# A change to a kernel

A Trainium2 kernel in raw Bass. Each change is traced through the code before it is run; then its result is given, and at the end why.

## The inputs

From the reference program:

~~~python
kernel_name = 'mk_gnn_preln_d2_gnn_r32_1cb998'
~~~

The reference program's inputs, by name, type and shape:

~~~text
x: float32 [50000, 64]
src: int32 [50000]
dst: int32 [50000]
edge_attr_16: float32 [50000, 16]
edge_weight: float32 [50000]
L1_gnn_W_att1: float32 [144, 144]
L1_gnn_b_att1: float32 [144]
L1_gnn_W_att2: float32 [1, 144]
L1_gnn_b_att2: float32 [1]
L1_gnn_W_lin: float32 [64, 64]
L1_gnn_b_lin: float32 [64]
L1_gnn_W_ih: float32 [192, 64]
L1_gnn_b_ih: float32 [192]
L1_gnn_W_hh: float32 [192, 64]
L1_gnn_b_hh: float32 [192]
~~~

## The kernel

This version passes the check below. Parts that the changes do not touch are left out, as marked.

~~~python
from contextlib import ExitStack
# ... lines 2 to 7 stand in the diff
ACT = mybir.ActivationFunctionType
AX = mybir.AxisListType
P = 128
N = 50000
E = 50000
D = 64
# ... lines 14 to 19 stand in the diff
IT = NB // 2
FULL = N // J
REST = N - FULL * J
ROW_FIX = NP
ROW_ZERO = NP + P
ROWS = NP + 2 * P
PAD_KEY = 60000
OOB = 1000000.0
BIG = 1.0e30
TINY = 2.0 ** -116
# ... lines 30 to 33 left out
def build(nc, x, src, dst, edge_attr, edge_weight, W_att1, b_att1, W_att2, b_att2, W_lin, b_lin,
          W_ih, b_ih, W_hh, b_hh, out):
    with ExitStack() as ctx:
        def sb(name, shape, dt=F32):
            return ctx.enter_context(nc.sbuf_tensor(name, shape, dt))
        def sem(name):
# ... lines 40 to 46 stand in the diff
        t_sorted = dram("t_sorted", [SORT, 1], I32)
        t_edge = dram("t_edge", [NP, ED + 1])
        t_xh = dram("t_xh", [NP, P])
        t_h2 = dram("t_h2", [NP, D])
        t_last = dram("t_last", [1, J * D])
        def rows(t):
            return t[0:NP, :].rearrange("(p j) f -> p (j f)", j=J)
# ... lines 54 to 60 stand in the diff
        end_d = sb("end_d", [P, J])
        dinv = sb("dinv", [P, J])
# ... lines 63 to 75 stand in the diff
        tile_a = sb("tile_a", [P, J + 2])
        tile_b = sb("tile_b", [P, J + 2])
        tile_c = sb("tile_c", [P, J + 2])
        tile_d = sb("tile_d", [P, J + 2])
        rstd = w_e
        shift = m_all
        work = sb("work", [P, 6 * 512])
        sx = [work[:, k * 512:(k + 1) * 512] for k in range(2)]
        kx = work[:, 1024:1536].bitcast(I32)
# ... lines 85 to 96 stand in the diff
        sst = [sb(f"sst{h}", [P, B], I32) for h in range(2)]
        ea7 = [work[:, 1792 + h * B * ED:1792 + (h + 1) * B * ED] for h in range(2)]
        eaT = [work[0:B * ED, 2016 + h * P:2016 + (h + 1) * P] for h in range(2)]
        ftS = [work[:, h * B * P:(h + 1) * B * P] for h in range(2)]
# ... lines 101 to 107 stand in the diff
        R = [sb(f"R{h}", [P, B * (D + 1)]) for h in range(2)]
        O = [sb(f"O{h}", [P, B * (D + 2)]) for h in range(2)]
# ... lines 110 to 113 left out
        row1 = sb("row1", [1, 3 * (P + 1)])
        row2 = sb("row2", [1, 2 * P])
        cT = sb("cT", [D + 1, P])
        co = sb("co", [D + 1, P + 1])
        fixr = sb("fixr", [P, D + 1])
        cbc = sb("cbc", [P, D + 1])
# ... lines 120 to 132 left out
        brow = O2[1][0:1, :]
        nrow = O2[0][0:1, 0:5 * D]
        rowt = O[0][0:1, 3 * D:3 * D + H1]
        hrow = O[0][0:1, 0:3 * D]
        rhs_n = sb("rhs_n", [P, 5 * D])
# ... lines 138 to 158 stand in the diff
        fix_ready = [sem(f"fix_ready{k}") for k in range(4)]
        fix_stored = [sem(f"fix_stored{k}") for k in range(4)]
        w_step = sem("w_step")
        w_copied = sem("w_copied")
        w_bias = sem("w_bias")
# ... lines 164 to 166 left out
        rhs_zero, e_placed = sem("rhs_zero"), sem("e_placed")
# ... lines 168 to 174 stand in the diff
            def __init__(self, name):
# ... lines 176 to 202 left out
        C_C, C_IN, C_DEND, C_G0S, C_CS, C_NBC, C_NBG, C_MCI, C_MCO, C_ME, C_X0, C_X1, C_T0, C_T1, C_T2, C_T3, C_E0 = range(17)
        def col(k):
            return cols[:, k:k + 1]
        def at(tile, b, w=1, n=B):
            return tile[:, bass.ds(b * (n * w), n * w)]
# ... lines 208 to 223 left out
        def attention_loop(engine, step):
            for s in range(4):
                step(s, s, True, s > 0)
            with engine.Fori(1, NB // 4) as t:
# ... lines 228 to 234 stand in the diff
            def load(tile, c0, src_flat, w, s):
                for a, b in ((0, 112), (112, FULL)):
                    sp.dma_start(tile[a:b, c0:c0 + J * w],
                                 src_flat[a * J * w:b * J * w].rearrange("(p j) -> p j", j=J * w)).then_inc(s, 16)
# ... lines 239 to 260 stand in the diff
                sp.dma_start(wcat[0:b - a, k, D:P], W_att1[a:b, D + ED:H1]).then_inc(ld_w, 16)
                sp.dma_start(wea[0:b - a, k, :], W_att1[a:b, D:D + ED]).then_inc(ld_w, 16)
            for k, (a, b) in enumerate(((0, P), (P, 3 * D))):
                sp.dma_start(wih[0:b - a, k, :], W_ih[a:b, :]).then_inc(ld_w, 16)
                sp.dma_start(whh[0:b - a, k, :], W_hh[a:b, :]).then_inc(ld_w, 16)
            sp.dma_start(wlin[:, D:P], W_lin).then_inc(ld_w, 16)
            sp.dma_start(bcol[:, :], b_lin.rearrange("(p a) -> p a", a=1)).then_inc(ld_w, 16)
            for t, c, v, n in ((brow, 0, b_ih, 3 * D), (brow, 3 * D, b_hh, 3 * D), (brow, 6 * D, b_lin, D),
# ... lines 269 to 274 stand in the diff
            sp.dma_start(rows(t_edge), edge_s[:, :]).then_inc(edge_stored, 16)
            sp.wait_ge(sort_done, 1)
            flat = t_sorted.rearrange("n a -> (n a)")
            sp.dma_start(flat.rearrange("(p j) -> p j", j=512), sx[0][:, :].bitcast(I32)).then_inc(ld_sorted, 16)
            sp.wait_ge(ld_sorted, 16)
            sp.dma_start(key_s[:, 1:J + 1], flat[SORT0:].rearrange("(p j) -> p j", j=J)).then_inc(ld_sorted, 16)
            sp.dma_start(key_s[1:P, 0:1], t_sorted[SORT0 + J - 1:SORT - 1:J, :], allow_slow_non_contiguous=True).then_inc(ld_sorted, 16)
            sp.dma_start(key_s[0:P - 1, J + 1:J + 2], t_sorted[SORT0 + J:SORT:J, :], allow_slow_non_contiguous=True).then_inc(ld_sorted, 16)
            sp.wait_ge(w_copied, 3)
# ... lines 284 to 292 stand in the diff
                    sp.wait_ge(tw_h, 14 * t + 7 * h + 7)
                    sp.sem_inc(order_sp, 1)
                    sp.wait_ge(tw_p, 2 * t + h + 1)
                    sp.sem_inc(order_sp, 1)
                    sp.dma_start(at(h_rows, 2 * t + h, D + 2), O[h][:, :]).then_inc(tw_s[h], 16)
                    sp.wait_ge(tw_x, 2 * t + h + 1)
                    sp.sem_inc(order_sp, 1)
                    sp.dma_start(at(xa_rows, 2 * t + h, D), O2[h][:, :]).then_inc(tw_s[h], 16)
# ... lines 301 to 340 left out
        def _(pool):
# ... lines 342 to 345 left out
            def scatter(table, src_ap, idx, bound, s):
                pool.indirect_dma_start(out=table, out_offset=bass.IndirectOffsetOnAxis(ap=idx, axis=0), in_=src_ap,
# ... lines 348 to 373 stand in the diff
                    for h in range(2):
                        pool.wait_ge(ed_staged, b0 + 2 * t + h + 1)
                        pool.sem_inc(order, 1)
# ... lines 377 to 390 stand in the diff
                s = SW[k]
                w = D + 2 if k == 0 else D
                if k:
                    for h in range(2):
                        pool.wait_ge(SW[k - 1].s[h], 16 * IT)
                    pool.wait_ge(fix_stored[k - 1], 16)
                with pool.Fori(0, IT) as t:
                    for h in range(2):
                        pool.wait_ge(s.staged, 2 * t + h + 1)
                        pool.sem_inc(order, 1)
                        for i in range(B):
                            if k == 0:
# ... lines 403 to 409 stand in the diff
            with pool.Fori(0, IT) as t:
                for h in range(2):
                    pool.wait_ge(nu_staged, 2 * t + h + 1)
                    pool.sem_inc(order, 1)
                    for i in range(B):
                        gather(G[h][:, D * i:D * i + D], t_u[2], st[h][:, i:i + 1], ROWS - 1, nu_g[h])
            for h in range(2):
                pool.wait_ge(nu_s[h], 80 * IT)
# ... lines 418 to 449 left out
        def _(act):
            S = nc.scalar
# ... lines 452 to 467 stand in the diff
            S.copy(w1e[:, :], psH[1][0:ED, 0:H1]).then_inc(w_copied, 1)
            S.copy(whhT[:, :], psH[2][0:D, 0:3 * D]).then_inc(w_copied, 1)
            S.copy(rhs_n[0:D, 0:3 * D], psE[0:D, 0:3 * D]).then_inc(w_copied, 1)
            act.wait_ge(w_step, 2)
            S.copy(rhs_n[D:P, 0:2 * D], psH[0][D:P, 0:2 * D]).then_inc(w_copied, 1)
# ... lines 473 to 478 stand in the diff
                    act.wait_ge(tw_s[h], 32 * t)
                    for i in range(B):
                        c = (2 * t + h) * B + i
                        S.activation(O[h][:, i * (D + 2):i * (D + 2) + D], big[:, bass.ds(c * D, D)], ACT.Relu,
                                     bias=shift[:, bass.ds(c, 1)], scale=rstd[:, bass.ds(c, 1)]).then_inc(tw_h, 1)
            def edge_part(k):
                b0, n = ED_PARTS[k]
                for h in range(2):
                    S.copy(st[h][:, 0:B], perm_i[:, (b0 + h) * B:(b0 + h + 1) * B]).then_inc(ed_staged, 1)
                def take(b, h, more):
                    act.wait_ge(ed_g[h], 8 * B * (b + 2 - h))
                    S.copy(at(edge_s, b, ED + 1), G[h][:, 0:B * (ED + 1)]).then_inc(ed_c, 1)
                    if more:
                        act.wait_ge(ed_c, b + 1)
                        S.copy(st[h][:, 0:B], at(perm_i, b + 2)).then_inc(ed_staged, 1)
                with act.Fori(0, n - 1) as t:
                    for h in range(2):
                        take(b0 + 2 * t + h, h, True)
                for h in range(2):
                    take(b0 + 2 * n - 2 + h, h, False)
            for k in range(3):
                s = SW[k]
                lst = src_i if k == 0 else row_i
# ... lines 502 to 509 stand in the diff
                S.copy(st[1][:, 0:B], lst[:, B:2 * B]).then_inc(s.staged, 1)
                act.sem_inc(s.x, 14)
                with act.Fori(0, IT) as t:
                    for h in range(2):
                        b = 2 * t + h
                        if k == 0:
                            act.wait_ge(sw_small, 4 * b + 1)
                            S.activation(q7[h][1][:, :], q7[h][0][:, :], ACT.Sqrt).then_inc(sw_sq, 1)
                            act.wait_ge(sw_w, b + 1)
                            for i in range(B):
                                c = b * B + i
                                S.activation(big[:, bass.ds(c * D, D)], G[h][:, w * i:w * i + D], ACT.Copy,
                                             scale=w_e[:, bass.ds(c, 1)]).then_inc(s.v, 1)
                        act.wait_ge(s.v, 7 * b + 7)
                        act.wait_ge(s.g[h], 16 * B * (t + 1))
                        S.copy(st[h][:, 0:B], at(lst, b + 2)).then_inc(s.staged, 1)
                        act.wait_ge(s.s[h], 16 * t)
                        for i in range(B):
                            c = b * B + i
                            act.wait_ge(s.r, 7 * b + i + 2)
# ... lines 530 to 536 stand in the diff
            with act.Fori(0, IT) as t:
                for h in range(2):
# ... lines 539 to 541 left out
                    S.copy(st[h][:, 0:B], at(node_i, b + 2)).then_inc(nu_staged, 1)
                    act.wait_ge(nu_d, 16 * b + 14)
                    S.activation(q7[h][5][:, :], q7[h][4][:, :], ACT.Sqrt).then_inc(nu_q, 1)
# ... lines 545 to 556 left out
            def messages(b, k):
                h, w = k % 2, D + 1
                act.wait_ge(gr_den, b + 1)
                for i in range(B):
                    S.activation(G4[k][:, i * 3 * D + 2 * D:(i + 1) * 3 * D], R[h][:, i * w:i * w + D], ACT.Copy,
                                 scale=q7[h][2][:, i:i + 1]).then_inc(gr_u, 1)
# ... lines 563 to 610 left out
            act.wait_ge(sq_ask, 4)
            S.activation(gates[0][:, 0, 0:2 * D], gates[0][:, 0, 0:2 * D], ACT.Sigmoid).then_inc(sq_given, 1)
            act.wait_ge(sq_ask, 5)
            S.activation(gates[0][:, 0, 2 * D:3 * D], gates[0][:, 0, 2 * D:3 * D], ACT.Tanh).then_inc(sq_given, 1)
        @block.tensor
        def _(pe):
            T = nc.tensor
            turn = [0]
# ... lines 619 to 637 stand in the diff
            T.transpose(psH[0][:, P:H1], wcat[0:H1 - P, 1, :], ident[0:H1 - P, 0:H1 - P])
            T.transpose(psH[1][0:ED, 0:P], wea[:, 0, :], ident[:, :])
            T.transpose(psH[1][0:ED, P:H1], wea[0:H1 - P, 1, :], ident[0:H1 - P, 0:H1 - P])
            T.transpose(psH[2][0:D, 0:P], whh[:, 0, :], ident[:, :])
            T.transpose(psH[2][0:D, P:3 * D], whh[0:D, 1, :], ident[0:D, 0:D])
            T.transpose(psE[0:D, 0:P], wih[:, 0, :], ident[:, :])
            T.transpose(psE[0:D, P:3 * D], wih[0:D, 1, :], ident[0:D, 0:D]).then_inc(w_step, 1)
            pe.wait_ge(w_copied, 5)
# ... lines 646 to 651 stand in the diff
                asked()
                T.transpose(psC[:, P:P + D], co[0:D, 0:P], ident[0:D, 0:D]).then_inc(given, 1)
            pe.wait_ge(w_copied, 9)
            pe.wait_ge(e_placed, 16 * B)
            def layer_one(b, k):
# ... lines 657 to 660 left out
                for i in range(B):
                    mm = T.transpose(psT[i // 4][:, (i % 4) * P:(i % 4 + 1) * P], G4[k][:, i * 3 * D + D:(i + 1) * 3 * D],
# ... lines 663 to 675 left out
            def gru_products(b, k):
                pe.wait_ge(gr_u, 7 * b + 7)
                pe.wait_ge(at_c, 3 * b + 3)
                for i in range(B):
                    mm = T.transpose(psT[i // 4][:, (i % 4) * P:(i % 4 + 1) * P], G4[k][:, i * 3 * D + D:(i + 1) * 3 * D],
# ... lines 681 to 711 left out
        def _(dve):
# ... lines 713 to 715 left out
            def link(ins):
                steps[0] += 1
                ins.then_inc(dv, 1)
                dve.wait_ge(dv, steps[0])
            def exchange():
                turn[0] += 1
# ... lines 722 to 734 stand in the diff
            v.memset(rhs_e[:, :], 0.0).then_inc(rhs_zero, 1)
            for lst in (row_i, srcs_i, dsts_i, perm_i, scat_i):
# ... lines 737 to 739 left out
            dve.sem_inc(pads, 1)
            def runs(key, end):
                link(v.tensor_tensor(ta, key[:, 1:J + 1], key[:, 0:J], ALU.not_equal))
                link(v.tensor_tensor(tb, key[:, 1:J + 1], key[:, 2:J + 2], ALU.not_equal))
                link(v.tensor_copy(tc[:, 1:J], ta[:, 1:J]))
                link(v.memset(tc[:, 0:1], 0.0))
# ... lines 746 to 789 stand in the diff
            link(v.tensor_scalar(u1, u0, 16, None, ALU.logical_shift_left))
            link(v.tensor_tensor(u0, u1, lin, ALU.bitwise_or))
            link(v.tensor_scalar(mask[:, :], lin, 1, None, ALU.logical_shift_right))
# ... lines 793 to 808 left out
            def swap():
# ... lines 810 to 814 left out
                link(v.tensor_copy(sx[1 - k][:, :], psC[:, :]))
                cur[0] ^= 1
                swaps[0] += 1
# ... lines 818 to 823 stand in the diff
                        compare(bit - 9 if bit >= 9 else bit)
# ... lines 825 to 830 left out
            if cur[0]:
# ... lines 832 to 843 stand in the diff
            runs(key_s, end_s[:, :])
            link(v.tensor_scalar(start_s[:, :], ta, -BIG, None, ALU.mult))
            link(v.tensor_scalar(col(C_G0S), ta[:, 0:1], -1.0, 1.0, ALU.mult, ALU.add))
# ... lines 847 to 852 left out
            link(v.scalar_tensor_tensor(out=ta, in0=end_s[:, :], scalar=1.0, in1=key_s[:, 1:J + 1], op0=ALU.mult,
                                        op1=ALU.mult, accum_out=col(C_X0)))
            link(v.scalar_tensor_tensor(out=ta, in0=end_s[:, :], scalar=1.0, in1=end_s[:, :], op0=ALU.mult,
# ... lines 856 to 867 stand in the diff
                between(v.tensor_tensor(q, s6[:, :, 2], s6[:, :, 5], ALU.add))
# ... lines 869 to 871 left out
            norm(stats.rearrange("p (j w) -> p j w", w=6), ta, tb, tc, tb, link)
            dve.sem_inc(sq_ask, 1)
# ... lines 874 to 918 stand in the diff
                if k == 1:
                    dve.wait_ge(zeroed, 48)
                if k:
                    dve.wait_ge(SW[k - 1].x, 14 + J)
                else:
                    dve.wait_ge(tw_x, NB)
                v.memset(R[1][:, (B - 1) * D:B * D], 0.0).then_inc(s.r, 1)
# ... lines 926 to 974 left out
                link(v.scalar_tensor_tensor(out=fixr[:, 0:D], in0=psC[:, P:P + D], scalar=keep_d[:, 0:1], in1=F[:, 0:D],
                                            op0=ALU.mult, op1=ALU.add))
# ... lines 977 to 983 stand in the diff
            def defaults(b, h):
# ... lines 985 to 1030 left out
            def scores(b, k):
                h = k % 2
                for i in range(B):
                    if i % 3 == 0:
                        dve.wait_ge(at_h, 7 * b + min(i + 3, B))
                    v.scalar_tensor_tensor(out=hh[h][i], in0=psH[i // 3][:, (i % 3) * H1:(i % 3 + 1) * H1],
                                           scalar=0.0, in1=w2bc[:, :], op0=ALU.max, op1=ALU.mult,
                                           accum_out=score[h][:, i:i + 1]).then_inc(at_sc, 1)
# ... lines 1039 to 1187 left out
~~~

## The check

Each version is built for the chip and then run in the instruction-level simulator with its race detector on. The run must end, and the outputs must be finite and agree with the reference within bounds. A version can fail by a data race, a semaphore race, a deadlock, NaN or inf, wrong values, a read of memory that it has not written, or a refusal by the build. The simulator fills memory that was never written with NaN and refuses most reads of bytes that still belong to an earlier tile.

## Change 1, to the kernel above

~~~diff
--- before.py
+++ after.py
@@ -2,6 +2,7 @@
 import concourse.bass as bass
 from concourse import mybir
 F32 = mybir.dt.float32
+BF16 = mybir.dt.bfloat16
 I32 = mybir.dt.int32
 U32 = mybir.dt.uint32
 ALU = mybir.AluOpType
@@ -14,6 +15,7 @@
 ED = 16
 H1 = 2 * D + ED
 J = 392
+MID = J // 2
 NP = P * J
 B = 7
 NB = J // B
@@ -40,7 +42,6 @@
             return ctx.enter_context(nc.semaphore(name))
         def dram(name, shape, dt=F32):
             return nc.dram_tensor(name, shape, dt, kind="Internal").ap()
-        t_place = dram("t_place", [NP, 2])
         t_h = dram("t_h", [NP, D + 2])
         t_xa = dram("t_xa", [NP, D])
         t_u = [dram(f"t_u{k}", [ROWS, D]) for k in range(3)]
@@ -54,7 +55,6 @@
         big = sb("big", [P, J * D])
         edge_s = sb("edge_s", [P, J * (ED + 1)])
         key_d = sb("key_d", [P, J + 2], I32)
-        key_s = key_d
         src_i = sb("src_i", [P, J + 2 * B], I32)
         ew = sb("ew", [P, J])
         keep_d = sb("keep_d", [P, J])
@@ -63,13 +63,14 @@
         w_e = sb("w_e", [P, J])
         row_i = sb("row_i", [P, J + 2 * B], I32)
         place_v = sb("place_v", [P, J * 2])
-        node_v = place_v
+        key_s = place_v[:, 0:J + 2].bitcast(I32)
         node_i = src_i
         start_s = sb("start_s", [P, J])
         end_s = sb("end_s", [P, J])
         srcs_i = sb("srcs_i", [P, J + 2 * B], I32)
         dsts_i = sb("dsts_i", [P, J + 2 * B], I32)
-        place_i = dsts_i
+        p_e = dsts_i[:, 0:J].bitcast(F32)
+        j_e = row_i[:, 0:J].bitcast(F32)
         perm_i = sb("perm_i", [P, J + 2 * B], I32)
         scat_i = sb("scat_i", [P, J + 2 * B], I32)
         m_all = sb("m_all", [P, 1 + J])
@@ -85,12 +86,11 @@
         mask = work[:, 1536:2048].bitcast(U32)
         gray = work[:, 2048:2560].bitcast(U32)
         lin_i = work[:, 2560:3072].bitcast(U32)
-        stats = edge_s[:, 0:6 * J]
+        stats = work[:, 0:6 * J]
         ident = sb("ident", [P, P])
         ones = sb("ones", [P, P])
         cols = sb("cols", [P, 40])
-        pos = m_all[:, 0:J]
-        fixrow = sb("fixrow", [P, 1])
+        iota_b = tile_d[:, :].bitcast(BF16)[:, 0:J]
         fix_i = sb("fix_i", [P, 1], I32)
         fix_idx = sb("fix_idx", [P, 1], I32)
         st = [sb(f"st{h}", [P, 2 * B], I32) for h in range(2)]
@@ -101,7 +101,6 @@
         q14 = [sb(f"q14_{h}", [P, 2 * B]) for h in range(2)]
         e14 = [sb(f"e14_{h}", [P, 2 * B]) for h in range(2)]
         score = [sb(f"score{h}", [P, B]) for h in range(2)]
-        sv = [sb(f"sv{h}", [P, 2 * B]) for h in range(2)]
         G = [sb(f"G{h}", [P, B * 128]) for h in range(2)]
         V = [sb(f"V{h}", [P, B * (D + 1)]) for h in range(2)]
         zrow = V[1][:, :]
@@ -138,21 +137,25 @@
         b2c = sb("b2c", [P, 1])
         ps = [ctx.enter_context(nc.psum_tensor(f"ps{k}", [P, 512], F32)) for k in range(8)]
         psT, psH, psE, psC = ps[0:2], ps[2:5], ps[5], ps[6]
+        hist = [psT[0], psT[1], ps[7], psH[2]]
+        hot = [t[:, :].bitcast(BF16) for t in (V[0], V[1], R[0], R[1])]
+        hot_j = [t[:, 0:J] for t in hot]
+        hot_p = [[t[:, J + n * P:J + (n + 1) * P] for n in range(4)] for t in hot]
         pads = sem("pads")
         pool_pads = sem("pool_pads")
         consts = sem("consts")
         ld_dst, ld_src, ld_ew, ld_x = sem("ld_dst"), sem("ld_src"), sem("ld_ew"), sem("ld_x")
-        ld_ea, ld_key, ld_w, ld_node, ld_sorted = sem("ld_ea"), sem("ld_key"), sem("ld_w"), sem("ld_node"), sem("ld_sorted")
+        ld_ea, ld_key, ld_w, ld_sorted = sem("ld_ea"), sem("ld_key"), sem("ld_w"), sem("ld_sorted")
         zeroed = sem("zeroed")
-        place_set = sem("place_set")
-        place_pads = sem("place_pads")
+        hist_hot = sem("hist_hot")
+        hist_scaled = sem("hist_scaled")
+        hist_used = sem("hist_used")
         edge_ready = sem("edge_ready")
         edge_stored = sem("edge_stored")
         dv = sem("dv")
         ask = sem("ask")
         given = sem("given")
         sq_ask, sq_given = sem("sq_ask"), sem("sq_given")
-        place_ready = sem("place_ready")
         sort_done = sem("sort_done")
         order_s = sem("order_s")
         node_ready = sem("node_ready")
@@ -168,7 +171,6 @@
         bn = sem("bn")
         order_sp = sem("order_sp")
         order = sem("order")
-        ps_staged, ps_s = sem("ps_staged"), [sem(f"ps_s{h}") for h in range(2)]
         tw_h, tw_p, tw_x, tw_s = sem("tw_h"), sem("tw_p"), sem("tw_x"), [sem(f"tw_s{h}") for h in range(2)]
         ed_staged, ed_g, ed_c = sem("ed_staged"), [sem(f"ed_g{h}") for h in range(2)], sem("ed_c")
         class Sweep:
@@ -228,7 +230,7 @@
                 for k in range(4):
                     step(4 * t + k, k, True, True)
             step(NB, NB % 4, False, True)
-        ED_PARTS = [(0, 14), (28, 5), (38, 4), (46, 5)]
+        ED_PARTS = [(0, 14), (28, 7), (42, 3), (48, 2), (52, 2)]
         block = ctx.enter_context(nc.Block())
         @block.sync
         def _(sp):
@@ -239,22 +241,14 @@
                 sp.dma_start(tile[FULL:P, c0:c0 + REST * w],
                              src_flat[FULL * J * w:].rearrange("(p j) -> p j", j=REST * w)).then_inc(s, 16)
             sp.wait_ge(pads, 4)
+            sp.dma_start(kx[0:96, :], src[0:96 * 512].rearrange("(p j) -> p j", j=512)).then_inc(ld_key, 16)
+            sp.dma_start(kx[96:97, :], src[96 * 512:97 * 512].rearrange("(p j) -> p j", j=512)).then_inc(ld_key, 16)
+            sp.dma_start(kx[97:98, 0:E - 97 * 512], src[97 * 512:].rearrange("(p j) -> p j", j=E - 97 * 512)).then_inc(ld_key, 16)
             load(key_d, 1, dst, 1, ld_dst)
             sp.dma_start(key_d[1:P, 0:1], dst[J - 1:FULL * J:J].rearrange("(p a) -> p a", a=1), allow_slow_non_contiguous=True).then_inc(ld_dst, 16)
             sp.dma_start(key_d[0:FULL, J + 1:J + 2], dst[J:FULL * J + 1:J].rearrange("(p a) -> p a", a=1), allow_slow_non_contiguous=True).then_inc(ld_dst, 16)
             load(ew, 0, edge_weight, 1, ld_ew)
             load(src_i, 0, src, 1, ld_src)
-            sp.dma_start(kx[0:96, :], src[0:96 * 512].rearrange("(p j) -> p j", j=512)).then_inc(ld_key, 16)
-            sp.dma_start(kx[96:97, :], src[96 * 512:97 * 512].rearrange("(p j) -> p j", j=512)).then_inc(ld_key, 16)
-            sp.dma_start(kx[97:98, 0:E - 97 * 512], src[97 * 512:].rearrange("(p j) -> p j", j=E - 97 * 512)).then_inc(ld_key, 16)
-            sp.wait_ge(place_pads, 1)
-            sp.dma_start(rows(t_place), place_v[:, :]).then_inc(place_set, 16)
-            sp.wait_ge(pool_pads, 2)
-            load(big, 0, x.rearrange("n f -> (n f)"), D, ld_x)
-            er = edge_s[:, :].rearrange("p (j w) -> p j w", w=ED + 1)
-            for a, b, n in ((0, 112, J), (112, FULL, J), (FULL, P, REST)):
-                sp.dma_start(er[a:b, 0:n, 0:ED],
-                             edge_attr[a * J:a * J + (b - a) * n, :].rearrange("(p j) f -> p j f", j=n)).then_inc(ld_ea, 16)
             sp.wait_ge(zset, 2)
             for k, (a, b) in enumerate(((0, P), (P, H1))):
                 sp.dma_start(wcat[0:b - a, k, 0:D], W_att1[a:b, 0:D]).then_inc(ld_w, 16)
@@ -269,6 +263,12 @@
                                (b1row, 0, b_att1, H1), (rowt, 0, W_att2.rearrange("a b -> (a b)"), H1),
                                (row2, 2 * P - 1, b_att2, 1)):
                 sp.dma_start(t[0:1, c:c + n], v.rearrange("(a n) -> a n", a=1)).then_inc(ld_w, 16)
+            sp.wait_ge(pool_pads, 2)
+            load(big, 0, x.rearrange("n f -> (n f)"), D, ld_x)
+            er = edge_s[:, :].rearrange("p (j w) -> p j w", w=ED + 1)
+            for a, b, n in ((0, 112, J), (112, FULL, J), (FULL, P, REST)):
+                sp.dma_start(er[a:b, 0:n, 0:ED],
+                             edge_attr[a * J:a * J + (b - a) * n, :].rearrange("(p j) f -> p j f", j=n)).then_inc(ld_ea, 16)
             for k in range(3):
                 sp.dma_start(t_u[k][ROW_ZERO:ROWS, :], zrow[:, 0:D]).then_inc(zeroed, 16)
             sp.wait_ge(edge_ready, 1)
@@ -284,9 +284,6 @@
             sp.wait_ge(rhs_zero, 1)
             for i in range(B):
                 sp.dma_start(rhs_e[i * ED:(i + 1) * ED, i * H1:(i + 1) * H1], w1e[:, :]).then_inc(e_placed, 16)
-            for h in range(2):
-                sp.wait_ge(ps_s[h], 16 * B * IT)
-            sp.dma_start(node_v[:, :], rows(t_place)).then_inc(ld_node, 16)
             h_rows, xa_rows = rows(t_h), rows(t_xa)
             with sp.Fori(0, IT) as t:
                 for h in range(2):
@@ -348,26 +345,16 @@
                                         in_offset=None, bounds_check=bound, oob_is_err=False).then_inc(s, 16)
             pool.memset(ident[:, :], 0.0).then_inc(consts, 1)
             pool.iota(lin_i[:, :], pattern=[[1, 512]], base=0, channel_multiplier=512).then_inc(consts, 1)
-            pool.iota(pos[:, :], pattern=[[1, J]], base=0, channel_multiplier=J,
-                      allow_small_or_imprecise_dtypes=True).then_inc(consts, 1)
-            pool.iota(fixrow[:, :], pattern=[[0, 1]], base=ROW_FIX, channel_multiplier=1,
+            pool.iota(m_all[:, 0:J], pattern=[[1, J]], base=-MID, channel_multiplier=0,
                       allow_small_or_imprecise_dtypes=True).then_inc(consts, 1)
             pool.memset(ones[:, :], 1.0).then_inc(consts, 1)
-            pool.wait_ge(consts, 5)
+            pool.wait_ge(consts, 4)
             pool.affine_select(out=ident[:, :], in_=ident[:, :], compare_op=ALU.not_equal, fill=1.0, base=0,
                                pattern=[[-1, P]], channel_multiplier=1).then_inc(consts, 1)
-            pool.wait_ge(consts, 6)
+            pool.wait_ge(consts, 5)
             pool.memset(big[96:P, REST * D:J * D], 0.0).then_inc(pool_pads, 1)
             pool.wait_ge(pool_pads, 1)
             pool.memset(edge_s[96:P, REST * (ED + 1):J * (ED + 1)], 0.0).then_inc(pool_pads, 1)
-            pool.wait_ge(pool_pads, 2)
-            pool.wait_ge(place_set, 16)
-            with pool.Fori(0, IT) as t:
-                for h in range(2):
-                    pool.wait_ge(ps_staged, 2 * (2 * t + h) + 2)
-                    pool.sem_inc(order, 1)
-                    for i in range(B):
-                        scatter(t_place, sv[h][:, 2 * i:2 * i + 2], st[h][:, i:i + 1], NP - 1, ps_s[h])
             def edge_part(k):
                 b0, n = ED_PARTS[k]
                 with pool.Fori(0, n) as t:
@@ -377,14 +364,15 @@
                         for i in range(B):
                             w = ED + 1
                             gather(G[h][:, w * i:w * i + w], t_edge, st[h][:, i:i + 1], NP - 1, ed_g[h])
+            pool.wait_ge(edge_stored, 16)
+            pool.wait_ge(w_copied, 9)
+            edge_part(0)
             pool.wait_ge(ld_w, 16 * 18)
             pool.partition_broadcast(w2bc[:, :], rowt[0:1, :]).then_inc(w_done, 1)
             pool.partition_broadcast(b2c[:, :], row2[0:1, 2 * P - 1:2 * P]).then_inc(w_done, 1)
             pool.wait_ge(w_bias, 1)
             pool.partition_broadcast(bias_n[:, :], nrow[0:1, :]).then_inc(w_done, 1)
-            pool.wait_ge(edge_stored, 16)
-            pool.wait_ge(w_copied, 9)
-            edge_part(0)
+            edge_part(1)
             for h in range(2):
                 pool.wait_ge(tw_s[h], 32 * IT)
             for k in range(3):
@@ -403,7 +391,7 @@
                                 gather(G[h][:, w * i:w * i + w], t_h, st[h][:, i:i + 1], NP - 1, s.g[h])
                             else:
                                 gather(G[h][:, w * i:w * i + w], t_u[k - 1], st[h][:, i:i + 1], ROWS - 1, s.g[h])
-                edge_part(k + 1)
+                edge_part(k + 2)
             for h in range(2):
                 pool.wait_ge(SW[2].s[h], 16 * IT)
             pool.wait_ge(fix_stored[2], 16)
@@ -452,16 +440,6 @@
             def stage(b, h, lists, s):
                 for k, lst in enumerate(lists):
                     S.copy(st[h][:, k * B:k * B + B], at(lst, b)).then_inc(s, 1)
-            act.wait_ge(sq_ask, 1)
-            S.activation(tile_d[:, 0:J], tile_b[:, 0:J], ACT.Sqrt).then_inc(sq_given, 1)
-            act.wait_ge(place_ready, 1)
-            with act.Fori(0, IT) as t:
-                for h in range(2):
-                    act.wait_ge(ps_s[h], 16 * B * t)
-                    S.copy(st[h][:, 0:B], at(dsts_i, 2 * t + h)).then_inc(ps_staged, 1)
-                    S.copy(sv[h][:, :], at(place_v, 2 * t + h, 2)).then_inc(ps_staged, 1)
-            act.wait_ge(sq_ask, 2)
-            S.activation(tile_d[:, 0:J], tile_b[:, 0:J], ACT.Sqrt).then_inc(sq_given, 1)
             act.wait_ge(w_step, 1)
             S.copy(rhs1[:, 0:P], psH[0][:, 0:P]).then_inc(w_copied, 1)
             S.copy(rhs1[:, P:H1], psH[0][:, P:H1]).then_inc(w_copied, 1)
@@ -473,6 +451,17 @@
             S.copy(rhs_n[D:P, 3 * D:4 * D], psH[0][D:P, 2 * D:3 * D]).then_inc(w_copied, 1)
             S.copy(rhs_n[D:P, 4 * D:5 * D], psH[1][D:P, 0:D]).then_inc(w_copied, 1)
             S.copy(hrow[0:1, :], psH[2][0:1, 0:3 * D]).then_inc(w_copied, 1)
+            act.wait_ge(sq_ask, 1)
+            S.activation(tile_d[:, 0:J], tile_b[:, 0:J], ACT.Sqrt).then_inc(sq_given, 1)
+            with act.Fori(0, J // 4) as t:
+                for k in range(4):
+                    c = 4 * t + k
+                    act.wait_ge(hist_hot, 3 * c + 2)
+                    for n in range(2):
+                        S.activation(hot_p[k][1 + n], hot_p[k][0], ACT.Copy,
+                                     scale=place_v[:, bass.ds(c + n * J, 1)]).then_inc(hist_scaled, 1)
+            act.wait_ge(sq_ask, 2)
+            S.activation(tile_d[:, 0:J], tile_b[:, 0:J], ACT.Sqrt).then_inc(sq_given, 1)
             act.wait_ge(node_ready, 1)
             with act.Fori(0, IT) as t:
                 for h in range(2):
@@ -502,8 +491,8 @@
                 w = D + 2 if k == 0 else D
                 if k == 0:
                     for h in range(2):
-                        act.wait_ge(ed_g[h], 16 * B * ED_PARTS[0][1])
-                    act.wait_ge(ed_c, 2 * ED_PARTS[0][1])
+                        act.wait_ge(ed_g[h], 8 * B * ED_PARTS[2][0])
+                    act.wait_ge(ed_c, ED_PARTS[2][0])
                     act.wait_ge(tw_x, NB)
                     act.wait_ge(ld_src, 48)
                 S.copy(st[0][:, 0:B], lst[:, 0:B]).then_inc(s.staged, 1)
@@ -530,7 +519,7 @@
                             S.activation(O[h][:, D * i:D * i + D], R[h][:, D * i:D * i + D], ACT.Copy,
                                          scale=dinv[:, bass.ds(c, 1)]).then_inc(s.x, 1)
                 act.wait_ge(s.staged, NB + 2)
-                edge_part(k + 1)
+                edge_part(k + 2)
             act.wait_ge(nodes_listed, 1)
             S.copy(st[0][:, 0:B], node_i[:, 0:B]).then_inc(nu_staged, 1)
             S.copy(st[1][:, 0:B], node_i[:, B:2 * B]).then_inc(nu_staged, 1)
@@ -619,19 +608,7 @@
             def asked():
                 turn[0] += 1
                 pe.wait_ge(ask, turn[0])
-            pe.wait_ge(consts, 6)
-            asked()
-            T.transpose(psC[0:1, 0:P], tile_d[:, J - 1:J], ident[:, :])
-            T.transpose(psC[0:1, P:2 * P], col(C_C), ident[:, :]).then_inc(given, 1)
-            asked()
-            T.transpose(psC[:, 2 * P:2 * P + 1], row1[0:1, 0:P], ident[0:1, 0:1]).then_inc(given, 1)
-            asked()
-            T.transpose(psC[0:D + 1, 0:P], cbc[:, :], ident[:, :]).then_inc(given, 1)
-            for k in range(14):
-                asked()
-                for c in range(4):
-                    mm = T.transpose(psC[:, c * P:(c + 1) * P], sx[k % 2][:, c * P:(c + 1) * P], ident[:, :])
-                mm.then_inc(given, 1)
+            pe.wait_ge(consts, 5)
             pe.wait_ge(ld_w, 16 * 18)
             pe.wait_ge(pads, 5)
             T.transpose(psH[0][:, 0:P], wcat[:, 0, :], ident[:, :])
@@ -646,6 +623,38 @@
             T.matmul(psH[0][:, 0:3 * D], wlin[:, :], whhT[:, :], start=True, stop=True)
             T.matmul(psH[1][:, 0:D], wlin[:, :], ident[0:D, 0:D], start=True, stop=True)
             T.matmul(psH[2][0:1, 0:3 * D], bcol[:, :], whhT[:, :], start=True, stop=True).then_inc(w_step, 1)
+            for k in range(14):
+                asked()
+                for c in range(4):
+                    mm = T.transpose(psC[:, c * P:(c + 1) * P], sx[k % 2][:, c * P:(c + 1) * P], ident[:, :])
+                mm.then_inc(given, 1)
+            asked()
+            T.transpose(psC[0:1, 0:P], tile_d[:, J - 1:J], ident[:, :])
+            T.transpose(psC[0:1, P:2 * P], col(C_C), ident[:, :]).then_inc(given, 1)
+            asked()
+            T.transpose(psC[:, 2 * P:2 * P + 1], row1[0:1, 0:P], ident[0:1, 0:1]).then_inc(given, 1)
+            asked()
+            T.transpose(psC[0:D + 1, 0:P], cbc[:, :], ident[:, :]).then_inc(given, 1)
+            pe.wait_ge(w_copied, 9)
+            pe.sem_inc(hist_used, 4)
+            def histogram(c, k):
+                pe.wait_ge(hist_hot, 3 * c + 3)
+                pe.wait_ge(hist_scaled, 2 * c + 2)
+                for n in range(4):
+                    mm = T.matmul(hist[n][:, 0:J], hot_p[k][n], hot_j[k], start=isinstance(c, int) and c == 0,
+                                  stop=isinstance(c, int) and c == J - 1)
+                mm.then_inc(hist_used, 1)
+            for c in range(4):
+                histogram(c, c)
+            with pe.Fori(1, J // 4 - 1) as t:
+                for k in range(4):
+                    histogram(4 * t + k, k)
+            for c in range(J - 4, J):
+                histogram(c, c % 4)
+            asked()
+            T.transpose(psC[0:1, 0:P], tile_d[:, J - 1:J], ident[:, :]).then_inc(given, 1)
+            asked()
+            T.transpose(psC[:, 2 * P:2 * P + 1], row1[0:1, 0:P], ident[0:1, 0:1]).then_inc(given, 1)
             for k in range(3):
                 asked()
                 T.transpose(psC[0:D, 0:P], R[1][:, (B - 1) * D:B * D], ident[:, :]).then_inc(given, 1)
@@ -722,13 +731,11 @@
                 dve.sem_inc(ask, 1)
                 dve.wait_ge(given, turn[0])
             ta, tb, tc, td = tile_a[:, 0:J], tile_b[:, 0:J], tile_c[:, 0:J], tile_d[:, 0:J]
+            v.memset(kx[:, :], PAD_KEY).then_inc(pads, 1)
             v.memset(key_d[:, :], PAD_KEY).then_inc(pads, 1)
             v.memset(ew[:, :], 0.0).then_inc(pads, 1)
             v.memset(src_i[:, :], 0).then_inc(pads, 1)
-            v.memset(kx[:, :], PAD_KEY).then_inc(pads, 1)
             pl = place_v[:, :].rearrange("p (j w) -> p j w", w=2)
-            link(v.memset(pl[:, :, 1:2], 0.0))
-            v.memset(pl[:, :, 0:1], float(ROW_ZERO)).then_inc(place_pads, 1)
             v.memset(zrow[:, :], 0.0).then_inc(zset, 1)
             v.memset(wlin[:, :], 0.0).then_inc(zset, 1)
             link(v.memset(rhs_n[:, :], 0.0))
@@ -746,44 +753,30 @@
                 link(v.tensor_tensor_scan(td, tc, tc, 0.0, ALU.max, ALU.max))
                 link(v.tensor_scalar(tc, td, -1.0, 1.0, ALU.mult, ALU.add))
                 link(v.tensor_tensor(end, tc, tb, ALU.mult))
-            dve.wait_ge(ld_dst, 80)
-            dve.wait_ge(consts, 6)
-            runs(key_d, end_d[:, :])
-            link(v.tensor_scalar(keep_d[:, :], ta, -1.0, 1.0, ALU.mult, ALU.add))
-            link(v.tensor_tensor(col(C_C), tc[:, J - 1:J], keep_d[:, 0:1], ALU.mult))
-            link(v.tensor_scalar(td, tb, -OOB, OOB, ALU.mult, ALU.add))
-            link(v.tensor_tensor(place_i[:, 0:J], td, key_d[:, 1:J + 1], ALU.add))
-            dve.wait_ge(place_set, 16)
-            link(v.tensor_scalar(td, pos[:, :], fixrow[:, 0:1], None, ALU.subtract))
-            link(v.tensor_tensor(td, td, end_d[:, :], ALU.mult))
-            link(v.tensor_tensor(pl[:, :, 0], pos[:, :], td, ALU.subtract))
-            dve.wait_ge(ld_ew, 48)
-            link(v.tensor_tensor_scan(td, keep_d[:, :], ew[:, :], 0.0, ALU.mult, ALU.add))
-            exchange()
-            link(v.tensor_copy(row2[0:1, 0:P], psC[0:1, P:2 * P]))
-            link(v.tensor_tensor_scan(row1[:, 1:P + 1], row2[0:1, 0:P], psC[0:1, 0:P], 0.0, ALU.mult, ALU.add))
-            exchange()
-            link(v.tensor_tensor(col(C_IN), psC[:, 2 * P:2 * P + 1], keep_d[:, 0:1], ALU.mult))
-            link(v.scalar_tensor_tensor(out=pl[:, :, 1], in0=tc, scalar=col(C_IN), in1=td, op0=ALU.mult, op1=ALU.add))
-            dve.sem_inc(place_ready, 1)
-            link(v.tensor_scalar(tb, pl[:, :, 1], TINY, None, ALU.max))
-            dve.sem_inc(sq_ask, 1)
-            link(v.tensor_scalar(cbc[:, :], ones[:, 0:D + 1], col(C_C), None, ALU.mult))
-            exchange()
-            link(v.tensor_copy(cT[:, :], psC[0:D + 1, 0:P]))
-            dve.wait_ge(sq_given, 1)
-            link(v.reciprocal(ta, td))
-            link(v.scalar_tensor_tensor(out=dinv[:, :], in0=pl[:, :, 1], scalar=0.0, in1=ta, op0=ALU.is_gt, op1=ALU.mult))
-            link(v.scalar_tensor_tensor(out=ta, in0=end_d[:, :], scalar=1.0, in1=dinv[:, :], op0=ALU.mult, op1=ALU.mult,
-                                        accum_out=col(C_DEND)))
             er = edge_s[:, :].rearrange("p (j w) -> p j w", w=ED + 1)
-            dve.wait_ge(ld_ea, 48)
-            dve.wait_ge(pool_pads, 2)
-            link(v.tensor_copy(er[:, :, ED], key_d[:, 1:J + 1]))
-            dve.sem_inc(edge_ready, 1)
+            def split(x, q, r, t, q_i):
+                link(v.tensor_scalar(q_i, x, 1.0 / J, None, ALU.mult))
+                link(v.tensor_copy(q, q_i))
+                link(v.scalar_tensor_tensor(out=r, in0=q, scalar=-float(J), in1=x, op0=ALU.mult, op1=ALU.add))
+                link(v.tensor_scalar(t, r, 0.0, None, ALU.is_lt))
+                link(v.tensor_tensor(q, q, t, ALU.subtract))
+                link(v.scalar_tensor_tensor(out=r, in0=t, scalar=float(J), in1=r, op0=ALU.mult, op1=ALU.add))
+                link(v.tensor_scalar(t, r, float(J), None, ALU.is_ge))
+                link(v.tensor_tensor(q, q, t, ALU.add))
+                link(v.scalar_tensor_tensor(out=r, in0=t, scalar=-float(J), in1=r, op0=ALU.mult, op1=ALU.add))
+            def edge_begin():
+                for h in range(2):
+                    v.tensor_copy(st[h][:, 0:B], perm_i[:, h * B:(h + 1) * B]).then_inc(ed_staged, 1)
+            def edge_row(b, h, more):
+                dve.wait_ge(ed_g[h], 8 * B * (b + 2 - h))
+                v.tensor_copy(at(edge_s, b, ED + 1), G[h][:, 0:B * (ED + 1)]).then_inc(ed_c, 1)
+                if more:
+                    dve.wait_ge(ed_c, b + 1)
+                    v.tensor_copy(st[h][:, 0:B], at(perm_i, b + 2)).then_inc(ed_staged, 1)
             cur = [0]
             lin, u0, u1 = lin_i[:, :], sx[0][:, :].bitcast(U32), sx[1][:, :].bitcast(U32)
             dve.wait_ge(ld_key, 48)
+            dve.wait_ge(consts, 5)
             link(v.tensor_scalar(sx[1][:, :].bitcast(I32), kx[:, :], 32512.0, 256.0, ALU.is_ge, ALU.mult))
             link(v.scalar_tensor_tensor(out=sx[0][:, :].bitcast(I32), in0=kx[:, :], scalar=128.0,
                                         in1=sx[1][:, :].bitcast(I32), op0=ALU.add, op1=ALU.add))
@@ -818,6 +811,12 @@
             flip(0)
             for k in range(1, 17):
                 low = k - 1
+                if k == 12:
+                    dve.wait_ge(ld_ea, 48)
+                    dve.wait_ge(pool_pads, 2)
+                    dve.wait_ge(ld_dst, 80)
+                    link(v.tensor_copy(er[:, :, ED], key_d[:, 1:J + 1]))
+                    dve.sem_inc(edge_ready, 1)
                 if k >= 10:
                     swap()
                     for bit in range(k - 1, 6, -1):
@@ -832,12 +831,41 @@
                 link(v.tensor_copy(sx[0][:, :], sx[1][:, :]))
             link(v.memset(key_s[:, :], 0))
             dve.sem_inc(sort_done, 1)
+            dve.wait_ge(ld_dst, 80)
+            dve.wait_ge(consts, 5)
+            runs(key_d, end_d[:, :])
+            link(v.tensor_scalar(keep_d[:, :], ta, -1.0, 1.0, ALU.mult, ALU.add))
+            link(v.tensor_tensor(col(C_C), tc[:, J - 1:J], keep_d[:, 0:1], ALU.mult))
             dve.wait_ge(ld_sorted, 64)
             packed = key_s[:, :].bitcast(U32)
             hi, lo = tile_a[:, :].bitcast(U32), tile_b[:, :].bitcast(U32)
             link(v.tensor_scalar(hi, packed, 16, None, ALU.logical_shift_right))
             link(v.tensor_scalar(lo, packed, 0xFFFF, None, ALU.bitwise_and))
             link(v.tensor_scalar(perm_i[:, 0:J], lo[:, 1:J + 1], float(E), None, ALU.min))
+            edge_begin()
+            dve.wait_ge(ld_ew, 48)
+            link(v.tensor_tensor_scan(td, keep_d[:, :], ew[:, :], 0.0, ALU.mult, ALU.add))
+            exchange()
+            link(v.tensor_copy(row2[0:1, 0:P], psC[0:1, P:2 * P]))
+            link(v.tensor_tensor_scan(row1[:, 1:P + 1], row2[0:1, 0:P], psC[0:1, 0:P], 0.0, ALU.mult, ALU.add))
+            exchange()
+            link(v.tensor_tensor(col(C_IN), psC[:, 2 * P:2 * P + 1], keep_d[:, 0:1], ALU.mult))
+            link(v.scalar_tensor_tensor(out=j_e, in0=tc, scalar=col(C_IN), in1=td, op0=ALU.mult, op1=ALU.add))
+            link(v.tensor_scalar(tb, j_e, TINY, None, ALU.max))
+            dve.sem_inc(sq_ask, 1)
+            link(v.tensor_scalar(cbc[:, :], ones[:, 0:D + 1], col(C_C), None, ALU.mult))
+            exchange()
+            link(v.tensor_copy(cT[:, :], psC[0:D + 1, 0:P]))
+            dve.wait_ge(sq_given, 1)
+            link(v.reciprocal(ta, td))
+            link(v.scalar_tensor_tensor(out=dinv[:, :], in0=j_e, scalar=0.0, in1=ta, op0=ALU.is_gt, op1=ALU.mult))
+            link(v.scalar_tensor_tensor(out=ta, in0=end_d[:, :], scalar=1.0, in1=dinv[:, :], op0=ALU.mult, op1=ALU.mult,
+                                        accum_out=col(C_DEND)))
+            link(v.tensor_copy(ta, key_d[:, 1:J + 1]))
+            split(ta, tb, tc, td, scat_i[:, 0:J])
+            link(v.tensor_scalar(p_e, tb, -float(MID), None, ALU.add))
+            link(v.tensor_scalar(j_e, tc, -float(MID), None, ALU.add))
+            link(v.tensor_scalar(hi, packed, 16, None, ALU.logical_shift_right))
             link(v.tensor_scalar(tile_c[:, :], hi, 32768.0, -256.0, ALU.is_ge, ALU.mult))
             link(v.scalar_tensor_tensor(out=key_s[:, :], in0=hi, scalar=-128.0, in1=tile_c[:, :], op0=ALU.add, op1=ALU.add))
             link(v.tensor_scalar(srcs_i[:, 0:J], key_s[:, 1:J + 1], float(NP - 1), None, ALU.min))
@@ -856,12 +884,60 @@
                                         op1=ALU.mult, accum_out=col(C_X1)))
             link(v.tensor_scalar(col(C_X1), col(C_X1), -OOB, OOB, ALU.mult, ALU.add))
             link(v.tensor_tensor(fix_i[:, :], col(C_X0), col(C_X1), ALU.add))
+            dve.wait_ge(w_copied, 9)
+            link(v.tensor_tensor(nrow[0:1, 0:3 * D], brow[0:1, 0:3 * D], brow[0:1, 0:3 * D], ALU.max))
+            link(v.tensor_tensor(hrow[0:1, :], hrow[0:1, :], brow[0:1, 3 * D:6 * D], ALU.add))
+            link(v.tensor_tensor(nrow[0:1, 0:2 * D], nrow[0:1, 0:2 * D], hrow[0:1, 0:2 * D], ALU.add))
+            link(v.tensor_copy(nrow[0:1, 3 * D:4 * D], hrow[0:1, 2 * D:3 * D]))
+            link(v.tensor_copy(nrow[0:1, 4 * D:5 * D], brow[0:1, 6 * D:7 * D]))
+            dve.sem_inc(w_bias, 1)
+            w1, w2 = place_v[:, 0:J], place_v[:, J:2 * J]
+            bf = tile_a[:, :].bitcast(BF16)[:, 0:J]
+            link(v.tensor_copy(bf, ew[:, :]))
+            link(v.tensor_copy(w1, bf))
+            link(v.tensor_tensor(tb, ew[:, :], w1, ALU.subtract))
+            link(v.tensor_copy(bf, tb))
+            link(v.tensor_copy(w2, bf))
+            link(v.tensor_tensor(tc, tb, w2, ALU.subtract))
+            link(v.tensor_copy(iota_b, m_all[:, 0:J]))
             dve.wait_ge(ld_x, 48)
-            with dve.Fori(0, NB) as b:
-                for i in range(B):
-                    c = b * B + i
-                    v.bn_stats(stats[:, bass.ds(c * 6, 6)], big[:, bass.ds(c * D, D)]).then_inc(bn, 1)
+            dve.wait_ge(zeroed, 48)
+            with dve.Fori(0, NB // 4) as t:
+                for e in range(2):
+                    for i in range(2 * B):
+                        c, k = (4 * t + 2 * e) * B + i, (2 * e * B + i) % 4
+                        dve.wait_ge(hist_used, c + 1)
+                        p_c, j_c = p_e[:, bass.ds(c, 1)], j_e[:, bass.ds(c, 1)]
+                        v.tensor_scalar(hot_j[k], iota_b, j_c, None, ALU.is_equal).then_inc(hist_hot, 1)
+                        v.tensor_scalar(hot_p[k][0], iota_b[:, 0:P], p_c, None, ALU.is_equal).then_inc(hist_hot, 1)
+                        v.tensor_scalar(hot_p[k][3], iota_b[:, 0:P], p_c, tile_c[:, bass.ds(c, 1)], ALU.is_equal,
+                                        ALU.mult).then_inc(hist_hot, 1)
+                        v.bn_stats(stats[:, bass.ds(c * 6, 6)], big[:, bass.ds(c * D, D)]).then_inc(bn, 1)
+                    edge_row(2 * t + e, e, True)
+            dve.wait_ge(hist_used, J + 4)
             dve.wait_ge(bn, J)
+            link(v.tensor_copy(tb, hist[0][:, 0:J]))
+            link(v.tensor_copy(tc, hist[3][:, 0:J]))
+            link(v.tensor_tensor(tc, tc, hist[2][:, 0:J], ALU.add))
+            link(v.tensor_tensor(pl[:, :, 1], tc, hist[1][:, 0:J], ALU.add))
+            link(v.tensor_tensor_scan(td, tb, tb, 0.0, ALU.add, ALU.max))
+            exchange()
+            link(v.tensor_copy(row2[0:1, 0:P], psC[0:1, 0:P]))
+            link(v.tensor_tensor_scan(row1[:, 1:P + 1], row2[0:1, 0:P], row2[0:1, 0:P], 0.0, ALU.add, ALU.max))
+            exchange()
+            link(v.tensor_copy(col(C_IN), psC[:, 2 * P:2 * P + 1]))
+            link(v.tensor_scalar(ta, td, col(C_IN), -1.0, ALU.add, ALU.add))
+            split(ta, j_e, tc, td, dsts_i[:, 0:J])
+            link(v.tensor_tensor(tc, tb, tc, ALU.subtract))
+            link(v.tensor_scalar(tc, tc, 1.0, None, ALU.is_gt))
+            link(v.tensor_tensor(td, j_e, ta, ALU.subtract))
+            link(v.tensor_scalar(td, td, float(ROW_FIX), None, ALU.add))
+            link(v.tensor_tensor(td, td, tc, ALU.mult))
+            link(v.tensor_tensor(ta, ta, td, ALU.add))
+            link(v.tensor_scalar(tb, tb, 0.0, None, ALU.is_gt))
+            link(v.tensor_scalar(ta, ta, -float(ROW_ZERO), None, ALU.add))
+            link(v.tensor_tensor(ta, ta, tb, ALU.mult))
+            link(v.tensor_scalar(pl[:, :, 0], ta, float(ROW_ZERO), None, ALU.add))
             def norm(s6, s, d, q, var, between):
                 between(v.tensor_tensor(s, s6[:, :, 1], s6[:, :, 4], ALU.add))
                 between(v.tensor_tensor(d, s6[:, :, 1], s6[:, :, 4], ALU.subtract))
@@ -874,45 +950,26 @@
             dve.wait_ge(sq_given, 2)
             link(v.reciprocal(rstd[:, :], td))
             link(v.scalar_tensor_tensor(out=shift[:, 0:J], in0=ta, scalar=-0.5, in1=rstd[:, :], op0=ALU.mult, op1=ALU.mult))
-            dve.wait_ge(w_copied, 9)
-            for i in range(B):
-                pass
-            link(v.tensor_tensor(nrow[0:1, 0:3 * D], brow[0:1, 0:3 * D], brow[0:1, 0:3 * D], ALU.max))
-            link(v.tensor_tensor(hrow[0:1, :], hrow[0:1, :], brow[0:1, 3 * D:6 * D], ALU.add))
-            link(v.tensor_tensor(nrow[0:1, 0:2 * D], nrow[0:1, 0:2 * D], hrow[0:1, 0:2 * D], ALU.add))
-            link(v.tensor_copy(nrow[0:1, 3 * D:4 * D], hrow[0:1, 2 * D:3 * D]))
-            link(v.tensor_copy(nrow[0:1, 4 * D:5 * D], brow[0:1, 6 * D:7 * D]))
-            dve.sem_inc(w_bias, 1)
-            dve.wait_ge(ld_node, 16)
             dve.wait_ge(w_done, 3)
             dve.sem_inc(node_ready, 1)
             def node_row(t, h):
                 b = 2 * t + h
                 rows_h = O[h][:, :].rearrange("p (i w) -> p i w", w=D + 2)
                 dve.wait_ge(tw_s[h], 32 * t)
-                v.tensor_copy(rows_h[:, :, D:D + 2], at(node_v, b, 2).rearrange("p (i w) -> p i w", w=2)).then_inc(tw_p, 1)
+                v.tensor_copy(rows_h[:, :, D:D + 2], at(place_v, b, 2).rearrange("p (i w) -> p i w", w=2)).then_inc(tw_p, 1)
                 dve.wait_ge(tw_h, 7 * b + 7)
                 v.scalar_tensor_tensor(out=O2[h][:, :].rearrange("p (i w) -> p i w", w=D), in0=rows_h[:, :, 0:D],
                                        scalar=0.25, in1=at(big, b, D).rearrange("p (i w) -> p i w", w=D),
                                        op0=ALU.mult, op1=ALU.add).then_inc(tw_x, 1)
-            def edge_row(b, h, more):
-                dve.wait_ge(ed_g[h], 8 * B * (b + 2 - h))
-                v.tensor_copy(at(edge_s, b, ED + 1), G[h][:, 0:B * (ED + 1)]).then_inc(ed_c, 1)
-                if more:
-                    dve.wait_ge(ed_c, b + 1)
-                    v.tensor_copy(st[h][:, 0:B], at(perm_i, b + 2)).then_inc(ed_staged, 1)
-            n0 = ED_PARTS[0][1]
-            for h in range(2):
-                v.tensor_copy(st[h][:, 0:B], perm_i[:, h * B:(h + 1) * B]).then_inc(ed_staged, 1)
-            with dve.Fori(0, n0 - 1) as t:
+            def node_rows(t, more):
                 for e in range(2):
-                    for h in range(2):
-                        node_row(2 * t + e, h)
-                    edge_row(2 * t + e, e, True)
-            for e in range(2):
-                for h in range(2):
-                    node_row(2 * n0 - 2 + e, h)
-                edge_row(2 * n0 - 2 + e, e, False)
+                    for n in range(2):
+                        for h in range(2):
+                            node_row(4 * t + 2 * e + n, h)
+                    edge_row(ED_PARTS[1][0] + 2 * t + e, e, more)
+            with dve.Fori(0, NB // 8 - 1) as t:
+                node_rows(t, True)
+            node_rows(NB // 8 - 1, False)
             for k in range(3):
                 s = SW[k]
                 w = D + 2 if k == 0 else D
@@ -977,7 +1034,7 @@
                 link(v.tensor_scalar(fixr[:, 0:D], fixr[:, 0:D], col(C_DEND), None, ALU.mult))
                 dve.sem_inc(fix_ready[k], 1)
             dve.wait_ge(SW[2].x, 14 + J)
-            nv = node_v[:, :].rearrange("p (j w) -> p j w", w=2)
+            nv = place_v[:, :].rearrange("p (j w) -> p j w", w=2)
             link(v.tensor_copy(node_i[:, 0:J], nv[:, :, 0]))
             dve.sem_inc(nodes_listed, 1)
             v.tensor_scalar(fix_idx[:, :], fix_i[:, :], float(NP - 1), None, ALU.min).then_inc(fix_listed, 1)
~~~

### Trace

1. Hunks in order.
 - Constants: `BF16` and `MID` = 196 are new.
 - `t_place` goes. `key_s` moves from `key_d` into `place_v[:, 0:J + 2]`. `node_v`, `place_i`, `pos`, `fixrow` and `sv` go.
 - `p_e` aliases `dsts_i` and `j_e` aliases `row_i`. `stats` moves from `edge_s` to `work`, and `iota_b` sits in `tile_d`.
 - `hist` takes banks 0, 1, 7 and 4. `hot` lies in V[0], V[1], R[0], R[1].
 - Semaphores `hist_hot`, `hist_scaled` and `hist_used` replace the `place_*` ones and `ld_node`.
 - `ED_PARTS` has five parts.
 - SP loads keys first and weights before x, and drops the placement store and load.
 - Pool drops one iota and the scatter loop; `consts` ends at 5.
 - ACT does the weight copies first, then the square root, then a scaling loop.
 - PE does the weights, then 14 sort exchanges, three exchanges, the histogram and two exchanges.
 - DVE sorts first, then runs, weight split, histogram loop, row derivation and `node_rows`.

2. Sizes. V and R hold B*(D+1) = 455 fp32, which is 910 bf16. A slot needs 392 + 4*128 = 904, so it fits. `stats` needs 2352 of 3072 columns. `key_s` needs 394 of 784. `iota_b` takes 392 of 788 bf16. A hist output of 392 fp32 is 1568 bytes, inside one bank. No SBUF tensor is added.

3. Start-up waits. `consts` counts memset, iota, iota, memset = 4, then affine_select = 5; both printed waiters use 5. `pads` gets kx, key_d, ew, src_i = 4, and the later `dve.sem_inc(pads, 1)` makes 5 for PE. SP waits for `zset` 2 before the weights, and DVE raises those without waiting on SP. `pool_pads` no longer needs `place_set`. No cycle appears.

4. Exchange order. On DVE: sort swaps, then tile_d/C_C, row1, cbc, then after the histogram tile_d and row1. PE issues 14, then three, then the histogram, then two, so the order matches. PE's weight work comes first and needs `w_copied` 5, which ACT now reaches before `sq_ask`.

5. Histogram semaphores. PE does `pe.sem_inc(hist_used, 4)`. DVE column c waits for c + 1: columns 0 to 3 pass, column 4 needs 5, meaning histogram 0 is done. Column 391 needs 392 = 4 + 388, so histogram 387 has freed slot 3. The slot is `(2 * e * B + i) % 4`; c = 28t + 14e + i has the same residue. ACT waits for 3c + 2, so hot_j and hot_p[0] are complete, and gives two increments. PE waits for 3c + 3 and 2c + 2. PE's ranges are 0–3, 4–387 and 388–391. The final DVE wait is J + 4 = 396 = 4 + 392. Each semaphore has one incrementing engine.

6. Could ACT overwrite hot_p[k][1] while PE reads it? ACT's next write in that slot waits for a DVE increment that itself followed `hist_used` for the old column, so no.

7. PSUM flags. `start` is true only for Python c == 0, once in each of four banks. The output covers all four quadrants, and the Trainium skill states that later matmuls without the flag accumulate where bits are set. No printed matmul writes banks 0, 1, 7 or 4 in between. The old psH[2] content is read by ACT before `w_copied` 9, which PE waits on. DVE reads the banks after 396.

8. Who owned V and R before? V[1] is `zrow`, read by the zero DMAs; `dve.wait_ge(zeroed, 48)` precedes the loop. Any weight staging in hidden views is over at `w_copied` 9, which DVE also waits for. Later contents of V and R are set in hidden lines.

9. `place_v` lifetimes. `key_s` is zeroed before `sort_done`, loaded by `ld_sorted` 64, and read through the second `runs` and on to the `C_X0` sum after it. ACT reads `c + n * J` up to 783 behind `hist_hot`. `pl[:, :, 1]` is written after 396, and PE's count implies all ACT scaling. `node_row` follows linked writes.

10. Scratch tiles. After `runs(key_d)`, hi and lo take tile_a and tile_b while tc survives to form `j_e`. hi is recomputed after `split` destroyed tile_a. Before the loop tile_c holds the third weight part and tile_d the iota; neither is rewritten inside it. `p_e` and `j_e` must survive lines 847–852, which are left out. For `dsts_i`, the old ACT staging read it with no order against those lines. For `row_i` the deciding lines are not printed.

11. Values. The padding key 60000 gives q = 153, p_e = -43, outside iota -196 to -69, so it matches nothing. All iota values are at most 196 in magnitude, exact in bf16. The weight is split into three bf16 parts and summed in fp32. `split` corrects by one either way, so conversion rounding is harmless.

12. Row formula. Cumulative count minus one is the last edge e = 392q + r. The test `count - r > 1` means the run began in an earlier partition, and then the row is ROW_FIX + q. The old code also sent a run starting exactly at column 0 to the fix row, because `tc[:, 0:1]` is zeroed. Is the new row e wrong there? The sweep stores R times dinv for every position and that run has no carry, so row e is complete. Empty nodes get ROW_ZERO and degree 0, as before. The scan `add` then `max` of a nonnegative input is a running sum.

13. Edge rows. `edge_begin` stages 2; the histogram loop does 28 rows with staging, total 30. `node_rows` covers rows 28 to 41: the first six trips stage 12 more, total 42, and the last trip stages none. Pool part 0 needs at most 28, part 1 at most 42. ACT then waits for `ed_g` 8*7*42 = 2352 = 21 rows * 112, and `ed_c` 42. Parts 2 to 4 cover 42–47, 48–51, 52–55. Node rows 4t + 2e + n reach 27, all of IT.

14. edge_part(0) needs `edge_stored`, `w_copied` 9, and the staging by DVE's `edge_begin` and histogram loop, which does not wait on Pool beyond `ed_g`. `w_bias` is raised before that loop, so `w_done` 3 arrives and DVE passes. edge_part(1) matches `node_rows`.

15. `edge_s` and `work`. The edge store waits for `edge_ready` at k == 12, after `ld_ea` and `ld_dst`. Rows are overwritten only by gathered data, after `edge_stored`. bn_stats writes `work` after `ld_sorted` 64, so sx has been read.

16. Operand rules. Each DVE two-input op has at most one PSUM input: `tc` with `hist[2]`, then `hist[1]`. The two pointer scalars in hot_p[3] are both fp32. hot_p and hot_j are bf16 on both matmul sides.

17. Weighing. No fault is established. The riskiest new access is reuse of the hot slots, closed by `dve.wait_ge(hist_used, c + 1)`. What remains is hidden use of `row_i`, or of V and R contents. The forecast is a pass.

Verdict before the run: it passes the check (chance of passing: 77 in 100).

### Result

The version passed the check.

## Why change 1 passed

A near version failed with a data race:

~~~text
RaceCondition: Single-core race (core 0)
READ(work) without proper synchronization with prior op WRITE(work) which is Pool instruction #7, but this READ is only synchronized with Pool instructions through #4.
Prior Instruction I-383 :  PL Iota out=[dt.uint32@work_set+2560:[[3072, 128], [1, 512]]] pattern=[[1, 512]] base=0 channel_multiplier=512  update:S[consts]++1
Current Instruction I-4064 : DVE TensorTensor wait:S[dv]>=11 out=[dt.uint32@work_set:[[3072, 128], [1, 512]]] in=[dt.uint32@work_set+512:[[3072, 128], [1, 512]], dt.uint32@work_set+2560:[[3072, 128], [1, 512]]] op=AluOpType.bitwise_or  update:S[dv]++1
~~~

From that version to this one:

~~~diff
--- before.py
+++ after.py
@@ -777,4 +777,5 @@
             lin, u0, u1 = lin_i[:, :], sx[0][:, :].bitcast(U32), sx[1][:, :].bitcast(U32)
             dve.wait_ge(ld_key, 48)
+            dve.wait_ge(consts, 5)
             link(v.tensor_scalar(sx[1][:, :].bitcast(I32), kx[:, :], 32512.0, 256.0, ALU.is_ge, ALU.mult))
             link(v.scalar_tensor_tensor(out=sx[0][:, :].bitcast(I32), in0=kx[:, :], scalar=128.0,
~~~

The key sort now runs before the `runs(key_d, end_d[:, :])` block. In the old order that block's `dve.wait_ge(consts, 6)` stood ahead of the sort, so it also covered the sort's first read of `lin_i`. After the move, the sort's preceding waits include `dve.wait_ge(ld_key, 48)`, which covers the DMA loads of `kx` but not Pool's write of `lin_i`.

`lin_i` is filled by `pool.iota(lin_i[:, :], pattern=[[1, 512]], base=0, channel_multiplier=512).then_inc(consts, 1)` and first read by `link(v.tensor_tensor(u0, u1, lin, ALU.bitwise_or))`. The added `dve.wait_ge(consts, 5)` orders the two: the count reaches 5 only after all five Pool increments, the iota's among them.

The near version lacks exactly that line. Its message names the pair: Pool Iota I-383 writing `work_set+2560` and DVE TensorTensor I-4064 reading it with `op=AluOpType.bitwise_or`, where DVE is synchronized only "through #4" and the iota is #7. The later `dve.wait_ge(consts, 5)` before `runs` comes too late for this read.

The rule is the skill's: engines run independently and are ordered only through semaphores. The checker enforces it here.

On a chip. No chip run of this version is shown, and a pass in the simulator leaves that open.

The trace in hindsight. The forecast was right, but the trace never examined the line that the near version lacks. Step 3 only counted `consts` to 5 and noted "both printed waiters use 5", without asking what the sort's first reads need; that is an omission, since two waits do stand on DVE, though PE waits for 5 too.
So step 3's "both printed waiters" is false: four printed waits use 5, one on Pool, one on PE and two on DVE. Step 3 is also wrong that `pool_pads` "no longer needs `place_set`": in the old code both `pool_pads` memsets already stood ahead of `pool.wait_ge(place_set, 16)`. Step 10 is wrong that `split` destroyed tile_a: `split` only reads `ta`, and `link(v.reciprocal(ta, td))` had already overwritten `hi`.
Steps 5, 6 and 7 hold on recount: 392 + 4 = 396, and column 391 waits for 392.
Step 13's totals, 30, 42 and 2352, also hold.
Steps 8 and 10 rested partly on left-out lines. The result settles, for this simulator run, the doubts about `row_i`, V and R.

To carry over. When a block moves ahead of another on the same engine, list every wait the later block used to supply, and check each producer read by the moved block, such as a Pool iota, for a wait of its own before the first read.
